# A change to a kernel

A Trainium2 kernel in raw Bass. Each change is traced through the code before it is run; then its result is given, and at the end why.

## The inputs

From the reference program:

~~~python
kernel_name = 'mk_early_fusion_d1_tok_img768_r4_a8b857'
~~~

The reference program's inputs, by name, type and shape:

~~~text
x: float32 [32, 224, 224, 3]
txt: float32 [32, 77, 192]
L0_tok_W: float32 [3840, 192]
L0_tok_b: float32 [192]
L0_attn_ln_w: float32 [192]
L0_attn_w_comp: float32 [192, 128]
L0_attn_w_qkv: float32 [128, 576]
L0_attn_w_reso: float32 [128, 48]
L0_attn_qn_w: float32 [16]
L0_attn_kn_w: float32 [16]
L0_attn_w_outgate: float32 [128, 192]
L0_attn_head_decay: float32 [12]
L0_attn_temperature: float32 [1]
L0_attn_w_proj: float32 [192, 192]
L0_attn_memn_w: float32 [192]
L0_attn_ffn_ln_w: float32 [192]
L0_attn_w1: float32 [192, 512]
L0_attn_w2: float32 [192, 512]
L0_attn_w3: float32 [512, 192]
L0_ffn_router_w: float32 [8, 192]
L0_ffn_w1: float32 [8, 192, 768]
L0_ffn_b1: float32 [8, 768]
L0_ffn_w2: float32 [8, 768, 192]
L0_ffn_b2: float32 [8, 192]
~~~

## The kernel

This version passes the check below. Parts that the changes do not touch are left out, as marked.

~~~python
import concourse.bass as bass
from concourse import mybir
from contextlib import ExitStack
import numpy as np
B, IMG, P16, CIN, D = 32, 224, 16, 3, 192
G = IMG // P16
NPATCH, NTXT = G * G, 77
L = NPATCH + NTXT
CH = 91
NCH = L // CH
H, DH = 12, 16
GR = 3
KD = 96
LAT, HID = 128, 512
E, F = 8, 768
# ... lines 16 to 68 left out
class Memory:
    def __init__(self, nc, ctx):
# ... lines 71 to 77 left out
        self.h0 = nc.dram_tensor("tokens", (B + 2, L, D), f32, kind="Internal").ap()
        self.xs = nc.dram_tensor("dispatched", (E * CAP + T * (IDLE + 1), ROW), f32, kind="Internal").ap()
    def sb(self, name, shape, dt=f32):
        return self.ctx.enter_context(self.nc.sbuf_tensor(name, shape, dt))
# ... lines 82 to 86 left out
def patches(nc, mem, I):
    NG, HALF, WH = 4, G // 2, IMG * CIN // 2
    with ExitStack() as ctx:
        mem.ctx = ctx
        sb, sem, X, Y = mem.sb, mem.sem, mem.X, mem.Y
        xi = [sb(f"pixels{i}", [128, P16, WH]) for i in range(2)]
        wr = sb("w_raw", [128, 2, 5, CIN * D])
# ... lines 94 to 109 left out
        h0 = mem.h0
        block = ctx.enter_context(nc.Block())
        @block.sync
        def _(sp):
            sp.dma_start(mem.cst[:, :], I["const"]).then_inc(ld_c, 16)
            for hh in range(2):
                for k in range(5):
                    src = I["tok_W"].rearrange("(h p k c) d -> h k p c d", h=2, k=5, c=CIN)[hh, k]
                    sp.dma_start(wr[:, hh, k, :].rearrange("p (c d) -> p c d", c=CIN), src).then_inc(ld_w, 16)
            sp.dma_start(bias[:, :], I["tok_b"].partition_broadcast(128)).then_inc(ld_w, 16)
# ... lines 120 to 129 left out
            sp.dma_start(h0[0:B, NPATCH:L, :], I["txt"]).then_inc(st_txt, 16)
            sp.dma_start(h0[B:B + 2, :, :].rearrange("b l d -> (b l d)"),
                         I["txt"].rearrange("b l d -> (b l d)")[0:2 * L * D]).then_inc(st_txt, 16)
# ... lines 133 to 157 left out
        def _(dve):
# ... lines 159 to 161 left out
            def step(ins):
# ... lines 163 to 183 left out
            def tile(base, rows, edge, os_wait):
                def copy_out(u):
# ... lines 186 to 189 left out
                    nc.vector.tensor_tensor(os_[half][0:rows, at * D:(at + 1) * D],
                                            Y[(u // 2) % 2][u % 2][0:rows, 0:D],
                                            bias[0:rows, :], ALU.add).then_inc(ob, 1)
# ... lines 193 to 205 left out
        def _(act):
            def tile(base, loads, rows):
                def pack(u):
# ... lines 209 to 213 left out
                    nc.scalar.activation(xp[0:rows, u % 2, :].rearrange("p (c y x) -> p c y x", c=CIN, y=P16),
                                         src, ACT.Copy).then_inc(packed, 1)
# ... lines 216 to 220 left out
                for u in range(U):
                    act.wait_ge(tp, base + u + 1)
                    nc.scalar.activation(xt[:, u % 2, 0, :].rearrange("p (c r) -> p c r", c=CIN)[:, :, 0:rows],
                                         X[2 * (u % 2)][:, 0:CIN * 128].rearrange("p (c r) -> p c r", c=CIN)[:, :, 0:rows],
                                         ACT.Copy).then_inc(ev_a, 1)
# ... lines 226 to 231 left out
        def _(pe):
# ... lines 233 to 244 left out
            def products(u, base, rows, edge):
# ... lines 246 to 248 left out
                bank = Y[(u // 2) % 2][u % 2]
                parts = [(0, 32, (1, 0)), (32, 64, (0, 1))] if edge else [(0, rows, (0, 0))]
                for r0, r1, rowclass in parts:
                    for k in range(2 * CIN):
                        hh, c = k // CIN, k % CIN
# ... lines 254 to 269 left out
def sequences(nc, mem, I, out):
# ... lines 271 to 274 left out
    CW = 96
    LP = L + CW - CH
    SC, REST, QK, FB = (0, 1, 4, 5), (4, 5, 6), (7, 4, 5), (0, 6, 4, 0)
    with ExitStack() as ctx:
        mem.ctx = ctx
        sb, sem, X, Y, c = mem.sb, mem.sem, mem.X, mem.Y, mem.c
# ... lines 281 to 287 stand in the diff
        COS, SIN = sb("cos_w", [CH, NCH, 2, DH]), sb("sin_w", [CH, NCH, 2, DH])
        df, idf = sb("decay_to", [CH, NCH, H]), sb("decay_from", [CH, NCH, H])
        mhalf = sb("minus_half", [CH, NCH * 2 * H])
        tokno, base, pad_x = sb("token_number", [CH, NCH]), mem.base, mem.pad
        hh, xln, att, g2, h2 = [sb(n, [CH, 2, NCH, D]) for n in ("h", "x_ln", "att", "out_gate", "h2")]
        xn, xn2, v, x1, hx = [sb(n, [CH, NCH, D]) for n in ("x_n", "x_n2", "v", "x1", "h_plus_x1")]
        xt, xb = sb("x_t", [KD, 2, L]), sb("back_t", [KD, 2, L])
        stat, mv = sb("bn", [CH, 2, NCH, 6]), sb("mean_var", [CH, 2, NCH, 2])
        ve2, rs = sb("var_eps", [CH, 2, 2 * NCH]), sb("rstd", [CH, 2, 2 * NCH])
        tl, lat = sb("tanh_latent", [LAT, L]), sb("latent", [LAT, L])
        tg = sb("tanh_rest", [CH, NCH, NPAR + D])
        gt = sb("gate_tmp", [CH, 6, NCH * H])
        ve = sb("v_ext", [CH, NCH, H, 32])
        qa, qb, qc = [sb(n, [CH, NCH * NQK]) for n in ("qk", "qk_sq", "qk_rot")]
        ss, rq, nt = sb("qk_ss", [CH, NCH * 2 * H]), sb("qk_rstd", [CH, NCH * 2 * H]), sb("newton", [CH, NCH * 2 * H])
        qf = sb("qk_feat", [CH, NCH * 2 * H, 32])
        qt = sb("qk_feat_t", [128, 2, GR, LP])
        states = sb("states", [128, 2, GR, 4, 32])
        sm = sb("scores", [CH, 2, 4, GR * CH])
        ot = sb("att_sum_t", [128, NCH, GR * CH])
        dn, limit = sb("den", [CH, NCH, H]), sb("den_limit", [CH, NCH, H])
        sa, sae, rr = sb("sumsq", [CH, 2, NCH]), sb("meansq_eps", [CH, 2, NCH]), sb("rstd2", [CH, 2, NCH])
        junk = sb("squares", [CH, 2, NCH, D])
        th, hid = sb("tanh_h1", [128, HID // 128, L]), sb("ffn_hidden", [128, HID // 128, L])
        row = sb("rows", [CH, 2, 2, NCH, ROW])
        lg = sb("logits", [CH, NCH, E])
        mx, mi = sb("top_logits", [CH, NCH, 8]), sb("top_experts", [CH, NCH, 8], u32)
        tf, oh = sb("top_f", [CH, NCH, 2]), sb("one_hot", [CH, NCH, 2, E])
        ohs, rk = sb("picked", [CH, NCH, E]), sb("rank", [CH, NCH, E])
        rp, de = sb("rank_picked", [CH, NCH, 2, E]), sb("dest_f", [CH, NCH, 2])
# ... lines 318 to 322 left out
        h_used, h2_free, row_free = sem("h_used"), sem("h2_free"), sem("rows_free")
# ... lines 324 to 326 left out
        rest_mm, rest_a, rest_d = sem("rest_mm"), sem("rest_act"), sem("rest_dve")
        qk_mm, qk_sq = sem("qk_mm"), sem("qk_squared")
# ... lines 329 to 331 left out
        st_mm, st_d, sc_mm, sc_d, pv_mm = sem("state_mm"), sem("state_masked"), sem("score_mm"), sem("score_masked"), sem("pv_mm")
        ot_a, ot_mm = sem("att_sum_copied"), sem("att_sum_transposed")
        att_done, att_ss, att_rs = sem("att_done"), sem("att_sumsq"), sem("att_rstd")
        at_t, at_a, pr_mm, pr_d = sem("att_transposed"), sem("att_t_copied"), sem("proj_mm"), sem("proj_gated")
        x1_done, x1_ss, x1_rs, xn2_done = sem("x1_done"), sem("x1_sumsq"), sem("x1_rstd"), sem("xn2_done")
# ... lines 337 to 345 left out
        att_step, x1_step, tok_step, rows_numbered = sem("att_var_step"), sem("x1_var_step"), sem("token_step"), sem("rows_numbered")
        block = ctx.enter_context(nc.Block())
        bank = mem.ps
        two = lambda k, n: mem.psum[0:KD, k:k + 2, 0:n]
        def apart(eng):
            eng.sem_inc(waited, 1)
# ... lines 352 to 354 left out
        def _(sp):
            def w(dst, src, **how):
                sp.dma_start(dst, src, **how).then_inc(ld, 16)
            w(wcomp[:, :, :], I["attn_w_comp"].rearrange("(k p) n -> p k n", k=2))
            w(wproj[:, :, :], I["attn_w_proj"].rearrange("(k p) n -> p k n", k=2))
            w(wlat[:, 0:NQK], I["attn_w_qkv"][:, 0:NQK])
            w(wlat[:, NQK:NQK + NPAR], I["attn_w_reso"])
            w(wlat[:, NQK + NPAR:NQK + NPAR + D], I["attn_w_outgate"])
            w(wlat[:, NQK + NPAR + D:], I["attn_w_qkv"][:, NQK:])
            w(w12[:, :, 0, :], I["attn_w1"].rearrange("(k p) n -> p k n", k=2))
# ... lines 365 to 371 stand in the diff
            w(qkw[:, 1, :], I["attn_kn_w"].partition_broadcast(CH))
            w(temp[:, :], I["attn_temperature"].partition_broadcast(CH))
            w(decay[:, :], I["attn_head_decay"].partition_broadcast(CH))
            def load(b, n):
                sp.dma_start(hh[:, b], mem.h0[n].rearrange("(c p) d -> p c d", c=NCH)).then_inc(ld_h[b], 16)
# ... lines 377 to 383 left out
            with sp.Fori(0, NP) as i:
                for b in range(2):
                    n = i * 2 + b
                    wait = waiter(sp, n)
                    wait(h_used)
# ... lines 389 to 391 left out
                    sp.dma_start(out[bass.ds(i * (2 * L) + b * L, L), :].rearrange("(c p) d -> p c d", c=NCH),
                                 h2[:, b]).then_inc(st_h[b], 16)
# ... lines 394 to 399 left out
        def _(dve):
            V = nc.vector
            n = [0]
            def s(ins):
                ins.then_inc(setup, 1)
                n[0] += 1
                dve.wait_ge(setup, n[0])
            s(V.memset(pad_x[:, :, :], 0.0))
# ... lines 408 to 413 stand in the diff
            s(V.tensor_scalar(tokno[:, :], c("tokno", CH), float(-L), None, ALU.add))
            s(V.tensor_copy(base[:, :, :].rearrange("p c e -> p (c e)"), c("base", CH)))
# ... lines 416 to 448 left out
            def stats(src, j, s_, count):
                for q in range(NCH):
                    last = V.bn_stats(stat[:, j, q, :], src[:, q, :])
                last.then_inc(s_, 1)
                dve.wait_ge(s_, count)
# ... lines 454 to 456 left out
                last.then_inc(s_, 1)
                dve.wait_ge(s_, count + 1)
            def norm_in(n, lane, loads):
                dve.wait_ge(ld_h[lane], loads)
# ... lines 461 to 472 left out
            class Front:
                def __init__(self, n, lane):
                    self.n, self.lane, self.k, self.wait = n, lane, 0, waiter(dve, n)
                def link(self, ins):
                    ins.then_inc(front_step, 1)
                    self.k += 1
                    dve.wait_ge(front_step, self.n * FRONT + self.k)
# ... lines 480 to 487 stand in the diff
                def head_norm(self):
                    self.wait(qk_sq, NCH - 1, NCH)
                    hd = lambda t: t[:, :].rearrange("p (h d) -> p h d", d=DH)
                    self.link(V.tensor_reduce(ss[:, :], hd(qb), AX.X, ALU.add))
                    self.link(V.tensor_scalar(ss[:, :], ss[:, :], 1.0 / DH, 1e-6, ALU.mult, ALU.add))
                    self.link(V.tensor_scalar(rq[:, :].bitcast(i32), ss[:, :].bitcast(i32), 1, None, ALU.arith_shift_right))
                    self.link(V.tensor_scalar(rq[:, :].bitcast(i32), rq[:, :].bitcast(i32), -1.0, float(0x5f3759df), ALU.mult, ALU.add))
                    for _ in range(3):
                        self.link(V.tensor_tensor(nt[:, :], rq[:, :], rq[:, :], ALU.mult))
                        self.link(V.scalar_tensor_tensor(nt[:, :], nt[:, :], -0.5, ss[:, :], ALU.mult, ALU.mult))
                        self.link(V.scalar_tensor_tensor(rq[:, :], nt[:, :], 1.5, rq[:, :], ALU.add, ALU.mult))
                    V.tensor_tensor(hd(qa), hd(qa), rq[:, :].unsqueeze(2).to_broadcast([CH, NCH * 2 * H, DH]),
                                    ALU.mult).then_inc(qk_n, 1)
                def rotate(self):
                    self.wait(qk_n)
                    for q in range(NCH):
                        for half in range(2):
                            a, o = [t[:, q * NQK:(q + 1) * NQK].rearrange("p (k h d) -> p k h d", k=2, d=DH) for t in (qa, qb)]
                            o1, o2 = slice(half * 8, half * 8 + 8), slice(8 - half * 8, 16 - half * 8)
                            last = V.tensor_tensor(o[:, :, :, o1], a[:, :, :, o2],
                                                   SIN[:, q, :, o1].unsqueeze(2).to_broadcast([CH, 2, H, 8]), ALU.mult)
                    self.link(last)
                def rotated(self):
                    self.wait(qk_cos)
                    V.tensor_tensor(qc[:, :], qc[:, :], qb[:, :], ALU.add).then_inc(qk_rot, 1)
                def gate_argument(self):
                    par = tg[:, :, 0:NPAR].rearrange("p c (h j) -> p c h j", j=4)
                    g = [gt[:, j, :] for j in range(6)]
                    g3 = lambda a: a.rearrange("p (c h) -> p c h", c=NCH)
                    V.tensor_tensor(g3(g[0]), par[:, :, :, 1], par[:, :, :, 3], ALU.subtract)
                    self.link(V.tensor_scalar(g3(g[3]), par[:, :, :, 2], 1.0, None, ALU.add))
                    V.tensor_tensor(g[1], g[0], g[0], ALU.mult)
                    self.link(V.scalar_tensor_tensor(g3(g[3]), par[:, :, :, 0], 1.0, g3(g[3]), ALU.add, ALU.mult))
                    self.link(V.tensor_scalar(g[2], g[1], COS_POLY[7], None, ALU.mult))
                    for p in range(6, 0, -1):
                        self.link(V.scalar_tensor_tensor(g[2], g[2], COS_POLY[p], g[1], ALU.add, ALU.mult))
                    V.scalar_tensor_tensor(g[2], g[2], COS_POLY[0], g[3], ALU.add, ALU.mult).then_inc(gate_arg, 1)
                def gate(self):
                    self.wait(gate_th)
                    self.link(V.tensor_scalar(gt[:, 4, :], gt[:, 4, :], 0.6, 0.5, ALU.mult, ALU.add))
                    self.link(V.tensor_scalar(gt[:, 4, :], gt[:, 4, :], 0.05, 0.95, ALU.max, ALU.min))
                    V.tensor_tensor(gt[:, 5, :], gt[:, 4, :], idf[:, :, :].rearrange("p c h -> p (c h)"),
                                    ALU.mult).then_inc(gate_w, 1)
                def features(self):
                    self.wait(qk_exp)
                    hd = lambda t: t[:, :].rearrange("p (h d) -> p h d", d=DH)
                    V.scalar_tensor_tensor(qf[:, :, 0:DH], hd(qb), 1.0, hd(qa), ALU.min, ALU.add).then_inc(qf_done, 1)
                def state(self):
                    for k in range(2):
                        self.wait(st_mm, k, 2)
                        V.tensor_tensor(states[:, k, :, :, 0:VE],
                                        bank[6 + k][:, 0:GR * 128].rearrange("p (g r e) -> p g r e", g=GR, r=4)[:, :, :, 0:VE],
                                        c("headblock").rearrange("p (r e) -> p r e", r=4).unsqueeze(1).to_broadcast([128, GR, 4, VE]),
                                        ALU.mult).then_inc(st_d, 1)
                def scores(self, q):
                    for r in range(4):
                        self.wait(sc_mm, 4 * q + r, 4 * NCH)
                        V.tensor_tensor(sm[:, q % 2, r, :].rearrange("p (g t) -> p g t", g=GR),
                                        bank[SC[r]][0:CH, 0:GR * CW].rearrange("p (g t) -> p g t", g=GR)[:, :, 0:CH],
                                        c("causal", CH).unsqueeze(1).to_broadcast([CH, GR, CH]), ALU.mult).then_inc(sc_d, 1)
                def attention(self):
                    for q, n, k in ((0, 2, 0), (2, 1, 6)):
                        self.wait(ot_mm, q // 2, 2)
                        o = mem.psum[0:CH, k:k + n, 0:H * 32].rearrange("p c (h e) -> p c h e", e=32)
                        d = dn[:, q:q + n, :]
                        self.link(V.tensor_tensor(d, o[:, :, :, DH], limit[:, q:q + n, :], ALU.max))
                        self.link(V.reciprocal(d, d))
                        last = V.tensor_tensor(att[:, self.lane, q:q + n].rearrange("p c (h d) -> p c h d", d=DH), o[:, :, :, 0:DH],
                                               d.unsqueeze(3).to_broadcast([CH, n, H, DH]), ALU.mult)
                    last.then_inc(att_done, 1)
                def end(self):
                    assert self.k == FRONT, self.k
            class Back:
                def __init__(self, n, lane):
                    self.n, self.lane, self.k, self.wait = n, lane, 0, waiter(dve, n)
                def link(self, ins):
                    ins.then_inc(back_step, 1)
                    self.k += 1
                    dve.wait_ge(back_step, self.n * BACK + self.k)
                def project(self):
                    self.wait(att_rs)
                    self.wait(pr_mm)
                    for q in range(NCH):
                        last = V.scalar_tensor_tensor(x1[:, q, :], bank[2 + q // 2][0:CH, (q % 2) * D:(q % 2 + 1) * D],
                                                      rr[:, 0, q:q + 1], g2[:, self.lane, q, :], ALU.mult, ALU.mult)
                    last.then_inc(pr_d, 1)
                    self.wait(pr_d)
                    V.tensor_tensor(x1[:, :, :], x1[:, :, :], xln[:, self.lane], ALU.add).then_inc(x1_done, 1)
                def hidden(self, m):
                    k = FB[m]
                    self.wait(f_th, m, 4)
                    self.link(V.scalar_tensor_tensor(hid[:, m, :], th[:, m, :], 1.0, bank[k][:, 0:L], ALU.add, ALU.mult))
                    V.tensor_tensor(hid[:, m, :], hid[:, m, :], bank[k + 1][:, 0:L], ALU.mult).then_inc(f_d, 1)
                def residual(self):
                    self.wait(h2_free)
                    self.wait(h_used)
                    self.wait(w3_mm)
                    V.tensor_tensor(h2[:, self.lane, 0:3:2, :], hx[:, 0:3:2, :], bank[2][0:CH, 0:2 * D].rearrange("p (c d) -> p c d", c=2), ALU.add)
                    V.tensor_tensor(h2[:, self.lane, 1, :], hx[:, 1, :], bank[3][0:CH, 0:D], ALU.add).then_inc(h2_done, 1)
# ... lines 587 to 591 left out
                def norm_out(self):
                    self.wait(rstd2_done)
                    self.wait(row_free)
                    for q in range(NCH):
                        last = V.tensor_scalar(row[:, self.lane, 0, q, 0:D], h2[:, self.lane, q, :], mv[:, 1, q, 0:1], rs[:, 1, q:q + 1],
                                               ALU.subtract, ALU.mult)
# ... lines 598 to 604 stand in the diff
                    self.link(last)
                    apart(dve)
                    for q in range(NCH):
                        last = V.max_index(mi[:, q, :], mx[:, q, :], lg[:, q, :])
                    self.link(last)
# ... lines 610 to 614 left out
                def places(self):
# ... lines 616 to 626 left out
                    self.link(V.tensor_scalar(ew[:, 0, :], ew[:, 1, :], 1.0, None, ALU.add))
                    self.link(V.reciprocal(row[:, self.lane, 0, :, D + 1], ew[:, 0, :]))
                    V.tensor_tensor(row[:, self.lane, 1, :, D + 1], ew[:, 1, :], row[:, self.lane, 0, :, D + 1], ALU.mult).then_inc(dest_done, 1)
                def end(self):
                    assert self.k == BACK, self.k
# ... lines 632 to 638 stand in the diff
            norm_in(1, 1, 16)
            norm_out(1, 1)
            f.attention(); f.end()
            Front(1, 1).latent()
# ... lines 643 to 650 stand in the diff
                    k.hidden(0)
                    f.rotated()
                    f.gate()
# ... lines 654 to 659 left out
                    f.state()
                    k.norm_out()
                    f.scores(0)
                    f.scores(1)
                    k.top()
# ... lines 665 to 673 stand in the diff
        def _(act):
            A = nc.scalar.activation
            act.wait_ge(ld, 16 * 18)
            A(decay[:, :], decay[:, :], ACT.Tanh, scale=0.5).then_inc(act_tables, 1)
            act.wait_ge(tables, 1)
            A(logd[:, :], decay[:, :], ACT.Ln).then_inc(act_tables, 1)
            act.wait_ge(act_tables, 2)
            for q in range(NCH):
                A(df[:, q, :], logd[:, :], ACT.Exp, scale=c("pos1", CH)[:, q:q + 1]).then_inc(act_tables, 1)
            class Front:
                def __init__(self, n):
                    self.wait = waiter(act, n)
                def x_t(self):
                    self.wait(xn_t)
                    A(xt[:, :, :], two(4, L), ACT.Copy).then_inc(xt_done, 1)
                def latent(self):
                    self.wait(lat_mm)
                    A(tl[:, :], bank[7][:, 0:L], ACT.Tanh, scale=0.5).then_inc(lat_th, 1)
                def rest(self):
                    for q in range(NCH):
                        self.wait(rest_mm, q, NCH)
# ... lines 695 to 702 stand in the diff
                        A(qa[:, q * NQK:(q + 1) * NQK], src, ACT.Copy).then_inc(qk_sq, 1)
                def gate(self):
                    self.wait(gate_arg)
                    A(gt[:, 4, :], gt[:, 2, :], ACT.Tanh, scale=temp[:, :]).then_inc(gate_th, 1)
                def features(self):
                    self.wait(qk_rot)
                    A(qb[:, :], qc[:, :], ACT.Exp)
                    A(qa[:, :], qc[:, :], ACT.Relu).then_inc(qk_exp, 1)
                def qk_t(self):
                    for q in range(NCH):
                        self.wait(tq_mm, q, NCH)
                        src = mem.psum[:, (4, 6, 4)[q]:(4, 6, 4)[q] + 2, 0:GR * CH].rearrange("p k (g t) -> p k g t", g=GR)
                        A(qt[:, :, :, q * CH:(q + 1) * CH], src, ACT.Copy).then_inc(tq_a, 1)
                def sums(self, q):
                    self.wait(pv_mm, q, NCH)
                    A(ot[:, q, :], bank[(7, 6, 7)[q]][:, 0:GR * CH], ACT.Copy).then_inc(ot_a, 1)
            class Back:
                def __init__(self, n, lane):
                    self.lane, self.wait = lane, waiter(act, n)
                def sumsq(self, j, src, ready, done):
                    self.wait(ready)
                    for q in range(NCH):
                        last = A(junk[:, j, q, :], src[:, q, :], ACT.Square, scale=SCALE_MEAN, accum_out=sa[:, j, q:q + 1])
                    last.then_inc(done, 1)
                def copy_t(self, k, ready, done):
                    self.wait(ready)
                    A(xb[:, :, :], two(k, L), ACT.Copy).then_inc(done, 1)
                def norm2(self):
                    self.wait(x1_rs)
                    for q in range(NCH):
                        last = A(xn2[:, q, :], x1[:, q, :], ACT.Copy, scale=rr[:, 1, q:q + 1])
                    last.then_inc(xn2_done, 1)
                def tanh(self, m):
                    self.wait(f_mm, m, 4)
                    A(th[:, m, :], bank[FB[m]][:, 0:L], ACT.Tanh, scale=0.5).then_inc(f_th, 1)
                def row(self):
                    self.wait(flat_done)
                    A(row[:, self.lane, 1, :, 0:D], row[:, self.lane, 0, :, 0:D], ACT.Copy).then_inc(row_copied, 1)
                def top(self):
# ... lines 742 to 748 stand in the diff
                for b in range(2):
                    f, k = Front(i * 2 + (b + 1)), Back(i * 2 + b, b)
# ... lines 751 to 758 stand in the diff
                    k.tanh(0)
                    k.tanh(1)
                    k.tanh(2)
                    k.tanh(3)
                    f.features()
                    f.qk_t()
# ... lines 765 to 773 left out
        def _(pool):
            PO = nc.gpsimd
# ... lines 776 to 778 left out
            def norm(n):
                waiter(pool, n)(var_done)
                PO.tensor_tensor(rs[:, 0, :], ve2[:, 0, :], mhalf[:, 0:2 * NCH], ALU.pow).then_inc(rstd_done, 1)
            def cos(n):
                waiter(pool, n)(qk_n)
                for q in range(NCH):
                    a, o = [t[:, q * NQK:(q + 1) * NQK].rearrange("p (k h d) -> p k h d", k=2, d=DH) for t in (qa, qc)]
                    last = PO.tensor_tensor(o, a, COS[:, q, :, :].unsqueeze(2).to_broadcast([CH, 2, H, DH]), ALU.mult)
                last.then_inc(qk_cos, 1)
            def values(n):
                wait = waiter(pool, n)
                wait(gate_w)
                wait(rest_a, NCH - 1, NCH)
# ... lines 792 to 804 stand in the diff
            norm(1)
            def scatter(n, lane, sent_before):
# ... lines 807 to 811 left out
                for q in range(NCH):
                    for j in range(2):
                        PO.indirect_dma_start(out=mem.xs, out_offset=bass.IndirectOffsetOnAxis(ap=di[:, lane, q, j:j + 1], axis=0),
                                              in_=row[:, lane, j, q, :], in_offset=None).then_inc(sent[lane], 16)
                return sent_before + 16 * 2 * NCH
            def pair(i, first=False):
# ... lines 818 to 825 stand in the diff
                    PO.tensor_tensor(hx[:, :, :], hh[:, b], x1[:, :, :], ALU.add).then_inc(h_used, 1)
                    values(i * 2 + (b + 1))
                    if b or not first:
                        pool.wait_ge(sent[1 - b], arrived)
                        pool.sem_inc(row_free, 1)
                    wait(var2_done)
                    PO.tensor_tensor(rs[:, 1, 0:NCH], ve2[:, 1, 0:NCH], mhalf[:, 0:NCH], ALU.pow).then_inc(rstd2_done, 1)
                    PO.tensor_scalar(tokno[:, :], tokno[:, :], float(L), None, ALU.add).then_inc(tok_step, 1)
# ... lines 834 to 845 left out
        def _(pe):
            MM, TR = nc.tensor.matmul, nc.tensor.transpose
            ident = c("ident", CH)[:, 0:CH]
            pe.wait_ge(tables, 2)
            def transpose_rows(src, k, done):
# ... lines 851 to 853 left out
                last.then_inc(done, 1)
            def rows_out(w, ks, src, done):
# ... lines 856 to 859 left out
                last.then_inc(done, 1)
            class Front:
                def __init__(self, n):
                    self.wait = waiter(pe, n)
                def x_t(self):
                    self.wait(xn_done)
                    transpose_rows(xn, 4, xn_t)
                def latent(self):
                    self.wait(xt_done)
                    for kk in range(2):
                        last = MM(bank[7][:, 0:L], wcomp[:, kk, :], xt[:, kk, :], start=(kk == 0), stop=(kk == 1))
                    last.then_inc(lat_mm, 1)
                def rest(self, *chunks):
                    self.wait(lat_done)
                    for q in chunks:
                        MM(bank[REST[q]][0:CH, 0:NREST], lat[:, q * CH:(q + 1) * CH], wlat[:, NQK:],
                           start=True, stop=True).then_inc(rest_mm, 1)
                def qk(self):
                    for q in range(NCH):
                        if q:
                            self.wait(rest_d, q - 1, NCH)
                        MM(bank[QK[q]][0:CH, 0:NQK], lat[:, q * CH:(q + 1) * CH], wlat[:, 0:NQK],
                           start=True, stop=True).then_inc(qk_mm, 1)
                def qk_t(self):
                    self.wait(qf_done)
                    for q in range(NCH):
                        if q == 2:
                            self.wait(tq_a, 0, NCH)
                        for kk in range(2):
                            for g in range(GR):
                                h0 = (q * 2 + kk) * H + 4 * g
# ... lines 891 to 926 stand in the diff
                               start=True, stop=False)
# ... lines 928 to 934 stand in the diff
                        last = TR(bank[(0, 1, 6)[q]][0:CH, g * 128:(g + 1) * 128], ot[:, q, g * CH:(g + 1) * CH], mem.c("ident"))
                    if q:
                        last.then_inc(ot_mm, 1)
            class Back:
                def __init__(self, n, lane):
                    self.lane, self.wait = lane, waiter(pe, n)
# ... lines 941 to 964 left out
                def down_last(self):
                    for m in range(4):
                        last = MM(bank[2][0:CH, D:2 * D], hid[:, m, 2 * CH:3 * CH], w3[:, m, :], start=(m == 0), stop=(m == 3))
                    last.then_inc(w3_mm, 1)
                def flat_t(self):
                    self.wait(flat_done)
                    transpose_rows(row[:, self.lane, 0], 2, fl_t)
                def logits(self):
# ... lines 973 to 979 stand in the diff
                    self.wait(oh_done)
                    src = ohs[:, :, :].rearrange("p c e -> p (c e)")
# ... lines 982 to 989 stand in the diff
            with pe.Fori(0, NP) as i:
                for b in range(2):
                    f, k = Front(i * 2 + (b + 1)), Back(i * 2 + b, b)
                    k.att_t()
                    f.rest(0)
                    k.project()
                    f.rest(1, 2)
                    f.qk()
                    k.norm2_t()
                    for m in range(4):
                        k.up(m)
                        if m > 1:
                            k.down(m - 2)
                    k.down(2)
# ... lines 1004 to 1024 stand in the diff
    assert LAST == 1
    with ExitStack() as ctx:
        mem.ctx = ctx
        sb, sem, X, Y, c = mem.sb, mem.sem, mem.X, mem.Y, mem.c
        xr = sb("task_rows", [128, 2, TC, ROW])
        w1, w2 = sb("task_w1", [KD, 2, 2, F]), sb("task_w2", [128, 2, NM, D])
# ... lines 1031 to 1040 left out
        step, table_ready, tails = sem("table_step"), sem("table_ready"), sem("tails_stored")
# ... lines 1042 to 1051 left out
        def _(sp):
# ... lines 1053 to 1056 left out
            sp.wait_ge(tails, 16 * E)
            def load(j, p):
# ... lines 1059 to 1063 left out
                sp.dma_start(w1[:, p], I["ffn_w1"][bass.ds(e, 1), :, :].rearrange("o (k p) n -> p (o k) n", k=2)).then_inc(ld_w[p], 16)
                sp.wait_ge(w2_free, j + 1)
                sp.dma_start(b1[:, p], I["ffn_b1"][bass.ds(e, 1), :].rearrange("o (p m) -> p (o m)", m=NM)).then_inc(ld_w[p], 16)
                sp.dma_start(w2[:, p], I["ffn_w2"][bass.ds(e, 1), :, :].rearrange("o (p m) n -> p (o m) n", m=NM)).then_inc(ld_w[p], 16)
                sp.dma_start(b2[:, p, :], I["ffn_b2"][bass.ds(e, 1), :].rearrange("o n -> (o n)").partition_broadcast(128)).then_inc(ld_w[p], 16)
# ... lines 1069 to 1073 left out
        def _(dve):
            V = nc.vector
            n = [0]
            def s(ins):
                ins.then_inc(step, 1)
                n[0] += 1
                dve.wait_ge(step, n[0])
# ... lines 1081 to 1102 left out
            def rows_in(j, p):
                dve.wait_ge(tr, j + 1)
                V.tensor_copy(xt[:, p, 1, :], X[1][0:KD, 0:T]).then_inc(xt_d, 1)
# ... lines 1106 to 1122 left out
        def _(act):
            def rows_in(j, p):
                act.wait_ge(tr, j + 1)
                nc.scalar.activation(xt[:, p, 0, :], X[0][0:KD, 0:T], ACT.Copy).then_inc(xt_a, 1)
# ... lines 1127 to 1156 left out
        def _(pe):
            MM, TR = nc.tensor.matmul, nc.tensor.transpose
# ... lines 1159 to 1219 left out
~~~

## The check

Each version is built for the chip and then run in the instruction-level simulator with its race detector on. The run must end, and the outputs must be finite and agree with the reference within bounds. A version can fail by a data race, a semaphore race, a deadlock, NaN or inf, wrong values, a read of memory that it has not written, or a refusal by the build. The simulator fills memory that was never written with NaN and refuses most reads of bytes that still belong to an earlier tile.

## Change 1, to the kernel above

~~~diff
--- before.py
+++ after.py
@@ -281,7 +281,7 @@
         wcomp, wproj = sb("w_comp", [KD, 2, LAT]), sb("w_proj", [KD, 2, D])
         wlat = sb("w_latent", [LAT, NQK + NREST])
         w12, w3 = sb("w_12", [KD, 2, 2, HID]), sb("w_3", [128, HID // 128, D])
-        wr = sb("w_router", [KD, 2, E])
+        wr = sb("w_router", [KD, 2, CW])
         lnw = sb("norm_weights", [KD, 3, 2])
         qkw = sb("qk_norm_w", [CH, 2, DH])
         temp, decay, logd = sb("temperature", [CH, 1]), sb("decay", [CH, H]), sb("log_decay", [CH, H])
@@ -365,7 +365,7 @@
             w(w12[:, :, 1, :], I["attn_w2"].rearrange("(k p) n -> p k n", k=2))
             w(w3[:, :, :], I["attn_w3"].rearrange("(k p) n -> p k n", p=128))
             for k in range(2):
-                w(wr[:, k, :], I["ffn_router_w"].rearrange("e (k p) -> k p e", k=2)[k], allow_slow_non_contiguous=True)
+                w(wr[:, k, 0:E], I["ffn_router_w"].rearrange("e (k p) -> k p e", k=2)[k], allow_slow_non_contiguous=True)
             for j, n in enumerate(("attn_ln_w", "attn_memn_w", "attn_ffn_ln_w")):
                 w(lnw[:, j, :], I[n].rearrange("(k p) -> p k", k=2), allow_slow_non_contiguous=True)
             w(qkw[:, 0, :], I["attn_qn_w"].partition_broadcast(CH))
@@ -408,6 +408,7 @@
             V.tensor_copy(pad_x[:, :, D], c("padid")).then_inc(pad_ready, 1)
             s(V.memset(mhalf[:, :], -0.5))
             s(V.memset(qf[:, :, :], 0.0))
+            s(V.memset(wr[:, :, E:], 0.0))
             s(V.memset(ve[:, :, :, :], 0.0))
             s(V.memset(states[:, :, :, :, :], 0.0))
             s(V.memset(qt[:, :, :, L:], 0.0))
@@ -480,8 +481,8 @@
                 def latent(self):
                     self.wait(lat_th)
                     V.scalar_tensor_tensor(lat[:, :], tl[:, :], 1.0, bank[7][:, 0:L], ALU.add, ALU.mult).then_inc(lat_done, 1)
-                def out_gate(self):
-                    for q in range(NCH):
+                def out_gate(self, *chunks):
+                    for q in chunks:
                         self.wait(rest_a, q, NCH)
                         V.scalar_tensor_tensor(g2[:, self.lane, q, :], tg[:, q, NPAR:], 1.0,
                                                bank[REST[q]][0:CH, NPAR:NPAR + D], ALU.add, ALU.mult).then_inc(rest_d, 1)
@@ -598,7 +599,7 @@
                     last.then_inc(flat_done, 1)
                 def top(self):
                     self.wait(lg_mm)
-                    self.link(V.tensor_copy(lg[:, :, :], bank[2][0:CH, 0:NCH * E].rearrange("p (c e) -> p c e", c=NCH)))
+                    self.link(V.tensor_copy(lg[:, :, :], bank[2][0:CH, 0:NCH * CW].rearrange("p (c e) -> p c e", c=NCH)[:, :, 0:E]))
                     apart(dve)
                     for q in range(NCH):
                         last = V.max(mx[:, q, :], lg[:, q, :])
@@ -632,7 +633,7 @@
             norm_in(0, 0, 16)
             norm_out(0, 0)
             f = Front(0, 0)
-            f.latent(); f.out_gate(); f.head_norm(); f.gate_argument(); f.rotate(); f.rotated(); f.gate(); f.features()
+            f.latent(); f.out_gate(0, 1, 2); f.head_norm(); f.gate_argument(); f.rotate(); f.rotated(); f.gate(); f.features()
             f.state()
             for q in range(NCH):
                 f.scores(q)
@@ -643,8 +644,9 @@
             with dve.Fori(0, NP) as i:
                 for b in range(2):
                     f, k = Front(i * 2 + (b + 1), 1 - b), Back(i * 2 + b, b)
-                    f.out_gate()
+                    f.out_gate(0)
                     k.project()
+                    f.out_gate(1, 2)
                     f.head_norm()
                     f.gate_argument()
                     f.rotate()
@@ -665,9 +667,9 @@
                     f.scores(2)
                     norm_in(i * 2 + (b + 2), b, i * 16 + 32)
                     norm_out(i * 2 + (b + 2), b)
-                    k.places()
                     f.attention()
                     Front(i * 2 + (b + 2), b).latent()
+                    k.places()
                     f.end()
                     k.end()
         @block.scalar
@@ -695,8 +697,8 @@
                         src = bank[REST[q]][0:CH, 0:NREST]
                         A(tg[:, q, :], src[:, 0:NPAR + D], ACT.Tanh, scale=0.5)
                         A(v[:, q, :], src[:, NPAR + D:], ACT.Copy).then_inc(rest_a, 1)
-                def qk(self):
-                    for q in range(NCH):
+                def qk(self, *chunks):
+                    for q in chunks:
                         self.wait(qk_mm, q, NCH)
                         src = bank[QK[q]][0:CH, 0:NQK]
                         A(qb[:, q * NQK:(q + 1) * NQK], src, ACT.Square)
@@ -742,7 +744,7 @@
                     self.wait(top_done)
                     A(ew[:, 1, :], ew[:, 0, :], ACT.Exp).then_inc(ew_exp, 1)
             f = Front(0)
-            f.x_t(); f.latent(); f.rest(); f.qk(); f.gate(); f.features(); f.qk_t()
+            f.x_t(); f.latent(); f.rest(); f.qk(0, 1, 2); f.gate(); f.features(); f.qk_t()
             f.sums(0); f.sums(1); f.sums(2)
             Front(1).x_t(); Front(1).latent()
             with act.Fori(0, NP) as i:
@@ -751,8 +753,9 @@
                     k.copy_t(0, at_t, at_a)
                     k.sumsq(0, att[:, b], att_done, att_ss)
                     f.rest()
-                    f.qk()
+                    f.qk(0)
                     k.sumsq(1, x1, x1_done, x1_ss)
+                    f.qk(1, 2)
                     k.norm2()
                     k.copy_t(0, x2_t, x2_a)
                     f.gate()
@@ -792,13 +795,11 @@
                 PO.tensor_tensor(ve[:, :, :, 0:DH], v[:, :, :].rearrange("p c (h d) -> p c h d", d=DH),
                                  gt[:, 5, :].rearrange("p (c h) -> p c h", c=NCH).unsqueeze(3).to_broadcast([CH, NCH, H, DH]),
                                  ALU.mult).then_inc(ve_done, 1)
-            def root(n, j, ready, step, done):
+            def root(n, j, ready, done):
                 wait = waiter(pool, n)
                 wait(ready)
                 apart(pool)
-                PO.tensor_scalar(sae[:, j, :], sa[:, j, :], 1e-6, None, ALU.add).then_inc(step, 1)
-                wait(step)
-                PO.tensor_tensor(rr[:, j, :], sae[:, j, :], mhalf[:, 0:NCH], ALU.pow).then_inc(done, 1)
+                PO.tensor_scalar(rr[:, j, :], sa[:, j, :], 1e-6, -0.5, ALU.add, ALU.pow).then_inc(done, 1)
             norm(0)
             cos(0)
             values(0)
@@ -818,8 +819,8 @@
                 for b in range(2):
                     n = i * 2 + b
                     wait = waiter(pool, n)
-                    root(n, 0, att_ss, att_step, att_rs)
-                    root(n, 1, x1_ss, x1_step, x1_rs)
+                    root(n, 0, att_ss, att_rs)
+                    root(n, 1, x1_ss, x1_rs)
                     if b or not first:
                         arrived = scatter(i * 2 + (b - 1), 1 - b, i * (16 * 2 * NCH) - (0 if b else 16 * 2 * NCH))
                     cos(i * 2 + (b + 1))
@@ -891,36 +892,49 @@
                                 last = TR(bank[(4, 6, 4)[q] + kk][:, g * CH:(g + 1) * CH],
                                           qf[:, h0:h0 + 4, :].rearrange("p h d -> p (h d)"), ident)
                         last.then_inc(tq_mm, 1)
-                def state(self):
+                def state(self, s_):
                     self.wait(ve_done)
                     self.wait(tq_a, 1, NCH)
-                    for s_ in range(2):
-                        for g in range(GR):
-                            for q in range(s_ + 1):
-                                h0 = (q * 2 + 1) * H + 4 * g
-                                last = MM(bank[6 + s_][:, g * 128:(g + 1) * 128],
-                                          qf[:, h0:h0 + 4, :].rearrange("p h d -> p (h d)"),
-                                          ve[:, q, 4 * g:4 * g + 4, :].rearrange("p h e -> p (h e)"),
-                                          start=(q == 0), stop=(q == s_))
-                        last.then_inc(st_mm, 1)
-                def scores(self, q):
+                    for g in range(GR):
+                        for q in range(s_ + 1):
+                            h0 = (q * 2 + 1) * H + 4 * g
+                            last = MM(bank[6 + s_][:, g * 128:(g + 1) * 128],
+                                      qf[:, h0:h0 + 4, :].rearrange("p h d -> p (h d)"),
+                                      ve[:, q, 4 * g:4 * g + 4, :].rearrange("p h e -> p (h e)"),
+                                      start=(q == 0), stop=(q == s_))
+                    last.then_inc(st_mm, 1)
+                def heads(self, between=lambda: None):
+                    self.state(0)
+                    self.scores(0, 0, 1)
+                    self.state(1)
+                    self.scores(0, 2, 3)
+                    between()
+                    for q in range(NCH - 1):
+                        self.values(q, 0)
+                        self.scores(q + 1, 0, 1)
+                        self.values(q, 1)
+                        self.scores(q + 1, 2)
+                        self.values(q, 2)
+                        self.scores(q + 1, 3)
+                    self.values(NCH - 1, 0, 1, 2)
+                def scores(self, q, *rows):
                     if q == 0:
                         self.wait(tq_a, 2, NCH)
-                    for r in range(4):
+                    for r in rows:
                         if q:
                             self.wait(sc_d, 4 * (q - 1) + r, 4 * NCH)
                         for g in range(GR):
-                            last = MM(bank[SC[r]][0:CH, g * CW:(g + 1) * CW], qt[32 * r:32 * r + DH, 1, g, q * CH:(q + 1) * CH],
-                                      qt[32 * r:32 * r + DH, 0, g, q * CH:q * CH + CW], start=True, stop=True)
+                            last = MM(bank[SC[r]][0:CH, g * CW:(g + 1) * CW], qt[32 * r:32 * r + 32, 1, g, q * CH:(q + 1) * CH],
+                                      qt[32 * r:32 * r + 32, 0, g, q * CH:q * CH + CW], start=True, stop=True)
                         last.then_inc(sc_mm, 1)
-                def values(self, q):
+                def values(self, q, *groups):
                     self.wait(sc_d, 4 * q + 3, 4 * NCH)
                     if q < 2:
                         self.wait(st_d, 1, 2)
                     else:
                         self.wait(ot_a, 0, NCH)
                     to = bank[(7, 6, 7)[q]]
-                    for g in range(GR):
+                    for g in groups:
                         t = slice(g * CH, (g + 1) * CH)
                         if q:
                             MM(to[:, t], states[:, q - 1, g].rearrange("p r e -> p (r e)"), qt[:, 0, g, q * CH:(q + 1) * CH],
@@ -928,7 +942,8 @@
                         for r in range(4):
                             last = MM(to[32 * r:32 * r + 32, t], ve[:, q, 4 * g + r, :], sm[:, q % 2, r, t],
                                       start=(q == 0), stop=True)
-                    last.then_inc(pv_mm, 1)
+                    if g == GR - 1:
+                        last.then_inc(pv_mm, 1)
                 def sums_t(self, q):
                     self.wait(ot_a, q, NCH)
                     for g in range(GR):
@@ -973,7 +988,7 @@
                     self.wait(fl_a)
                     for q in range(NCH):
                         for kk in range(2):
-                            last = MM(bank[2][0:CH, q * E:(q + 1) * E], xb[:, kk, q * CH:(q + 1) * CH], wr[:, kk, :],
+                            last = MM(bank[2][0:CH, q * CW:(q + 1) * CW], xb[:, kk, q * CH:(q + 1) * CH], wr[:, kk, :],
                                       start=(kk == 0), stop=(kk == 1))
                     last.then_inc(lg_mm, 1)
                 def ranks(self):
@@ -982,8 +997,7 @@
                     MM(bank[3][0:CH, 0:NCH * E], c("before", CH), src, start=True, stop=True)
                     MM(bank[3][0:CH, 32:32 + NCH * E], c("ones", CH), src, start=True, stop=True).then_inc(rk_mm, 1)
             f = Front(0)
-            f.x_t(); f.latent(); f.rest(0, 1, 2); f.qk(); f.qk_t(); f.state(); f.scores(0)
-            f.scores(1); f.values(0); f.scores(2); f.values(1); f.values(2)
+            f.x_t(); f.latent(); f.rest(0, 1, 2); f.qk(); f.qk_t(); f.heads()
             Front(1).x_t()
             f.sums_t(0); f.sums_t(1); f.sums_t(2)
             Front(1).latent()
@@ -1004,21 +1018,14 @@
                     k.down(3)
                     k.down_last()
                     f.qk_t()
-                    f.state()
-                    f.scores(0)
-                    k.flat_t()
-                    f.scores(1)
-                    f.values(0)
+                    f.heads(k.flat_t)
                     k.logits()
-                    f.scores(2)
-                    f.values(1)
-                    f.values(2)
-                    k.ranks()
                     Front(i * 2 + (b + 2)).x_t()
                     f.sums_t(0)
                     f.sums_t(1)
                     f.sums_t(2)
                     Front(i * 2 + (b + 2)).latent()
+                    k.ranks()
 def experts(nc, mem, I, out):
     NM = F // 128
     NPAIR, LAST = NTASK // 2, NTASK % 2
~~~

### Trace

1. The diff, hunk by hunk.
 - `wr` widens from [KD,2,8] to [KD,2,96]. The DMA now fills columns 0:E, and a new memset covers columns E:.
 - DVE `out_gate(*chunks)` touches `g2`, `rest_d` and banks 4, 5, 6. In the loop it is split around `k.project()`.
 - DVE `top` reads bank 2 at stride 96 and keeps 8 of each 96 columns.
 - DVE `k.places()` moves behind `f.attention()` and the next `latent()`.
 - ACT `qk(*chunks)` is split around `k.sumsq(1, ...)`.
 - Pool `root` fuses add and pow, and drops `sae` and the step semaphores.
 - PE `state(s_)`, `scores(q, *rows)` and `values(q, *groups)` are split and driven by the new `heads(between)`. Scores contract over 32 rows.
 - PE `logits` writes 96 columns per chunk in bank 2.
 - PE loop: `f.heads(k.flat_t)`, then `k.logits()`, with `k.ranks()` moved last.

2. `wr`. Who writes columns 8:96 before PE reads `wr[:, kk, :]`? `s(V.memset(wr[:, :, E:], 0.0))` does, with its own wait. The DMA writes the disjoint 0:8. PE starts after `pe.wait_ge(tables, 2)`; the lines that raise `tables` are left out, but `wr` was already a setup table behind that wait. Growth is 2*88*4 = 704 bytes per partition, which is small, and the whole total cannot be formed because declarations are missing. Logit chunks occupy 0:96, 96:192 and 192:288 of bank 2, inside 512 fp32. `top` takes 0:8 of each, matching the columns of the real experts.

3. `out_gate` and ACT `qk` in the first loop trip (Front 1, Back 0). PE issues `rest(0)`, `project`, `rest(1, 2)`, `qk`. DVE `out_gate(0)` needs `rest_a` for chunk 0, which ACT gives after `rest_mm`. DVE `project` needs `att_rs`, from Pool's `root` on `att_ss`, which ACT raises before `f.rest()`. It also needs `pr_mm`, which PE issues before `rest(1, 2)`. ACT then needs `qk_mm` chunk 0 (no `rest_d` wait) and `x1_done` from DVE `project`, followed by `qk(1, 2)`. PE `qk` chunk 1 waits `rest_d` chunk 0, supplied before DVE `project`, and chunk 2 waits chunk 1, supplied after it. No cycle forms here. `g2` lanes differ: `out_gate` writes lane 1-b and `project` reads lane b.

4. `root`. Is `rr` overwritten too early? `rr[:, 0]` of n+1 needs `att_ss` of n+1, hence `att_done` of n+1, which DVE raises after `project` of n and its `pr_d` wait. `rr[:, 1]` of n+1 needs ACT's `sumsq(1)` of n+1, and that needs a PE and DVE chain well past `norm2` of n, whose `xn2_done` feeds PE. The fused instruction is on Pool with SBUF operands only, and `ALU.pow` already appears on that engine. The value is (sa+1e-6)^-0.5 as before. This closes.

5. Scores over 32 rows. Rows DH:32 of each head group come from `qf[:, :, 16:32]`. `s(V.memset(qf[:, :, :], 0.0))` clears them and `features` writes only `0:DH`. The extra products are 0*0. Column padding: for q=2 the slice ends at 182+96 = 278 = LP, and `qt[:, :, :, L:]` is memset. This closes.

6. `heads`, banks. `state(0)` writes bank 6 after `tq_a` chunk 1. Scores rows 0, 1 use banks 0, 1 after `tq_a` chunk 2. `state(1)` writes bank 7. Rows 2, 3 use banks 4, 5. `values(0)` in bank 7 waits `st_d` index 1, which covers both state reads. `values(2)` in bank 7 waits `ot_a` chunk 0. `sm[0]` is rewritten by DVE `scores(2)` only after `sc_mm` of chunk 2, whose matmuls follow all of `values(0)`. The Trainium skill's TensorE page says matmuls complete in program order, so that reuse is ordered. `pv_mm` rises only at g = 2, once per q. In the prologue DVE runs `state` and then scores for q = 0, 1, 2 with nothing between, so `heads()` completes and leaves `sc_d` = 12.

7. `heads` in the loop, trip 1, Front n=1 and Back n=0. Does the interleave suit DVE's order? The printed DVE order is:
 `f.state()`, `k.norm_out()`, `f.scores(0)`, `f.scores(1)`, `k.top()`, `f.scores(2)`.
 PE runs `state(0)`, rows 0, 1 of scores 0, `state(1)`, rows 2, 3, then `between()` = `k.flat_t`, whose `flat_done` comes from `norm_out`. DVE's `norm_out` needs `st_mm` for both states, already issued, so this passes.
 PE then does `values(0, 0)`, waiting `sc_d` at 12+3+1 = 16. DVE `scores(0)` brings it to 16. The rest of q=0 issues scores of chunk 1, DVE `scores(1)` brings `sc_d` to 20, and `values(1, ...)` waits for 12+7+1 = 20. Scores of chunk 2 wait for 17 to 20. All are met.

8. The last call inside `heads` is `self.values(NCH - 1, 0, 1, 2)`. Its first line is `self.wait(sc_d, 4 * q + 3, 4 * NCH)` with q = 2: 12+11+1 = 24. The four missing increments come only from DVE `scores(2)`.
 DVE is at `k.top()`, whose first line is `self.wait(lg_mm)`, value 1 for Back 0. `lg_mm` is raised only by `last.then_inc(lg_mm, 1)` in PE `logits`.
 PE's new order is `f.heads(k.flat_t)` and then `k.logits()`. The old order put `k.logits()` before `f.scores(2)` and both later `values` calls, so DVE could leave `top` in time.
 Could another increment reach 24? DVE's `sc_d` stands at 12+8 = 20, and no other engine's printed code raises it. Could `lg_mm` already be 1? The prologue calls no `logits`. PE waits for DVE's `scores(2)`, DVE waits for PE's `logits`, and neither engine passes its own wait. This is a closed cycle.

9. `places` and `ranks`, briefly. `ranks` writes bank 3, and `places` presumably reads it (its body is left out). In the old order `att_done` came after `places`, so the next `att_t` and `project`, which use bank 3, were behind the read. Now `att_done` and `lat_done` both precede `places`, and the printed waits do not order the next `project` behind that read. The waits of PE `project` are left out, so this is only a possible race. It lies after the point where trip 1 stops.

10. Weighing. The cycle of steps 7 and 8 is certain on every schedule and occurs in the first loop trip. The possible bank 3 race needs execution beyond it. The earlier hunks close. The forecast is a deadlock, with PE held at `sc_d` 24 and DVE at `lg_mm` 1.

Verdict before the run: it deadlocks (chance of passing: 3 in 100).

### Result

The version was refused by the build.

~~~text
AssertionError: tensor_scalar on nc.gpsimd: op0=add and op1=pow must each be one of bypass, add, subtract, mult, max, min, is_equal, is_gt, is_ge, is_le, is_lt, the Pool engine's TENSOR_SCALAR op set (neuron-cc: NCC_IXCG966 "Instruction engine check failed (Pool)"; a bit-vector op pair is a Vector-engine-only form there, NCC_IBIR766). not_equal and the bit-vector ops run on nc.vector.tensor_scalar; divide, pow, mod and abs_max on neither engine's tensor_scalar
  line 776, in sequences: @block.gpsimd
  line 842, in _: pair(0, first=True)
  line 822, in pair: root(n, 0, att_ss, att_rs)
  line 802, in root: PO.tensor_scalar(rr[:, j, :], sa[:, j, :], 1e-6, -0.5, ALU.add, ALU.pow).then_inc(done, 1)
~~~

## Trying a fix

The build refuses `PO.tensor_scalar(rr[:, j, :], sa[:, j, :], 1e-6, -0.5, ALU.add, ALU.pow)` in `root`, reached from `pair(0, first=True)` through `root(n, 0, ...)`. Pool's tensor_scalar admits add but not pow, and the message denies pow to Vector's too. The fused line set it off; step 4 took pow from Pool's `tensor_tensor`. The repair restores add, wait on `step`, and that pow form for both calls. Three hidden orders are mended as well. Step 8's cycle needs `logits` between chunk 0's values and `scores(2)`. Step 9's read likely needs `dest_done` before the next `project`. Splitting `out_gate` puts its bank 6 read after `project`, so `up(1)`, whose waits are left out, likely needs the last `rest_d`.

~~~diff
--- before.py
+++ after.py
@@ -796,9 +796,11 @@
                                  gt[:, 5, :].rearrange("p (c h) -> p c h", c=NCH).unsqueeze(3).to_broadcast([CH, NCH, H, DH]),
                                  ALU.mult).then_inc(ve_done, 1)
-            def root(n, j, ready, done):
+            def root(n, j, ready, step, done):
                 wait = waiter(pool, n)
                 wait(ready)
                 apart(pool)
-                PO.tensor_scalar(rr[:, j, :], sa[:, j, :], 1e-6, -0.5, ALU.add, ALU.pow).then_inc(done, 1)
+                PO.tensor_scalar(sae[:, j, :], sa[:, j, :], 1e-6, None, ALU.add).then_inc(step, 1)
+                wait(step)
+                PO.tensor_tensor(rr[:, j, :], sae[:, j, :], mhalf[:, 0:NCH], ALU.pow).then_inc(done, 1)
             norm(0)
             cos(0)
@@ -820,6 +822,6 @@
                     n = i * 2 + b
                     wait = waiter(pool, n)
-                    root(n, 0, att_ss, att_rs)
-                    root(n, 1, x1_ss, x1_rs)
+                    root(n, 0, att_ss, att_step, att_rs)
+                    root(n, 1, x1_ss, x1_step, x1_rs)
                     if b or not first:
                         arrived = scatter(i * 2 + (b - 1), 1 - b, i * (16 * 2 * NCH) - (0 if b else 16 * 2 * NCH))
@@ -904,5 +906,5 @@
                                       start=(q == 0), stop=(q == s_))
                     last.then_inc(st_mm, 1)
-                def heads(self, between=lambda: None):
+                def heads(self, between=lambda: None, logits=lambda: None):
                     self.state(0)
                     self.scores(0, 0, 1)
@@ -917,4 +919,6 @@
                         self.values(q, 2)
                         self.scores(q + 1, 3)
+                        if q == 0:
+                            logits()
                     self.values(NCH - 1, 0, 1, 2)
                 def scores(self, q, *rows):
@@ -1010,4 +1014,5 @@
                     f.rest(1, 2)
                     f.qk()
+                    f.wait(rest_d, NCH - 1, NCH)
                     k.norm2_t()
                     for m in range(4):
@@ -1019,6 +1024,5 @@
                     k.down_last()
                     f.qk_t()
-                    f.heads(k.flat_t)
-                    k.logits()
+                    f.heads(k.flat_t, k.logits)
                     Front(i * 2 + (b + 2)).x_t()
                     f.sums_t(0)
@@ -1027,4 +1031,5 @@
                     Front(i * 2 + (b + 2)).latent()
                     k.ranks()
+                    k.wait(dest_done)
 def experts(nc, mem, I, out):
     NM = F // 128
~~~

Pool again runs only forms that built before. PE issues `logits` after all of `values(0)` and before `scores(2)`, as originally, so DVE can leave `top` and bring `sc_d` to 24. The waits on `rest_d` and `dest_done` need only work already served, and the original `att_done` also followed `places`. Space does not change. The risk is an order in left-out ACT lines or PE waits that the other moves disturb, or another count on `dest_done`. A pass is likely. Chance of passing: 80 in 100.

The patched version passed the check.

The run confirms that the patched version builds and passes; it was not run on a chip. Restoring the two steps of `root` cures the refusal and gives up the fused instruction, and moving `logits` removes the cycle. The waits on `rest_d` and `dest_done` were guessed at left-out lines. `k.wait(dest_done)` holds PE until DVE's `places` ends; that work need not be done when PE reaches the wait, but by the printed lines it needs nothing that PE issues later. The wait stands earlier than `project` requires, since the next `att_t` and `rest(0)` are held too. The fix's statement that step 8's cycle needs `logits` before `scores(2)` is too strict: the PE wait that closes the cycle is in the last `values` call, so `logits` need only come before that call to break it.

## Why change 1 failed

An op is legal only for an instruction and engine together; the build's message supplies that rule. Before the change, Pool's scalar form did only the addition, and the power ran in a two-tensor instruction against `mhalf`, filled with -0.5. That split kept these lines legal.

On a chip. The build refuses this version, so no program exists and nothing reaches a chip.

The trace in hindsight. Step 4 went wrong. It closed with "`ALU.pow` already appears on that engine", and legality was carried from one instruction to another without a check. The printed `mhalf` tensor, filled with -0.5 to serve as a `pow` operand, was the sign to test the scalar form.

Steps 7 and 8 describe a cycle that the printed lines support. It was never run, since the build refused first. The patched version does not have it: `heads` calls `logits()` at the end of the q == 0 pass, before the last values. Step 10 ranked the cycle first although a build refusal precedes any schedule, and its "The earlier hunks close" is false for the `root` hunk.

Step 9 wrongly gives bank 3 to `att_t`; `k.copy_t(0, at_t, at_a)` reads banks 0 and 1. Its possible race with `project` is not there: PE `project` also waits on `rk_read`, which DVE's `places` raises at its last read of bank 3. Bank 6 between `out_gate(1, 2)` and `up(1)` the trace did not examine; the patched version has PE wait on `rest_d` there.

To carry over. When a change fuses ops into one `tensor_scalar` on Pool, check each op against that instruction's own set on that engine; `pow` in `tensor_tensor` there does not make it legal in `tensor_scalar`.
